# A change to a kernel

A Trainium2 kernel in raw Bass. Each change is traced through the code before it is run; then its result is given, and at the end why.

## The inputs

From the reference program:

~~~python
kernel_name = 'mk_adaln_d1_jaxref_r8_3ce4e8'
_drawn_inputs = setup_inputs
def setup_inputs(seed: int=0):
    np.random.seed(seed)
    _w = jnp.asarray
    def _L0_attn_setup():
        import jax, jax.numpy as jnp
        import numpy as np
        B, S, D = (4, 256, 128)
        H = 16
        HD = D // H
        key = jax.random.key(seed)
        ks = jax.random.split(key, 5)
        x = jax.random.normal(ks[0], (B, S, D), dtype=jnp.float32)
        w_qkv = jax.random.normal(ks[1], (3 * D, D), dtype=jnp.float32) * (1.0 / np.sqrt(D))
        b_qkv = jax.random.normal(ks[2], (3 * D,), dtype=jnp.float32) * 0.01
        w_out = jax.random.normal(ks[3], (D, D), dtype=jnp.float32) * (1.0 / np.sqrt(D))
        b_out = jax.random.normal(ks[4], (D,), dtype=jnp.float32) * 0.01
        return {'x': x, 'w_qkv': w_qkv, 'b_qkv': b_qkv, 'w_out': w_out, 'b_out': b_out}
    _L0_attn_in = _L0_attn_setup()
    def _L0_ffn_setup():
        import jax, jax.numpy as jnp
        import numpy as np
        import math
        DMODEL = 128
        DFF = 512
        NUM_EXPERTS = 8
        TOPK = 2
        CAP_FACTOR = 1.25
        EPS = 1.1920929e-07
        def _trunc_normal(key, shape, fan_in, scale=1.0):
            std = scale * (1.0 / fan_in) ** 0.5
            return jax.random.truncated_normal(key, -2.0, 2.0, shape, jnp.float32) * std
        key = jax.random.key(seed)
        ks = jax.random.split(key, 5)
        return {'x': jax.random.normal(ks[0], (2, 256, DMODEL), jnp.float32), 'router_weight': _trunc_normal(ks[1], (NUM_EXPERTS, DMODEL), DMODEL), 'ff_pre_act_weight': _trunc_normal(ks[2], (NUM_EXPERTS, DFF, DMODEL), DMODEL), 'gate_weight': _trunc_normal(ks[3], (NUM_EXPERTS, DFF, DMODEL), DMODEL), 'ff_post_act_weight': _trunc_normal(ks[4], (NUM_EXPERTS, DMODEL, DFF), DFF)}
    _L0_ffn_in = _L0_ffn_setup()
    _L0_c = _w((lambda *s: np.random.randn(*s).astype(np.float32) * 0.05)(4, 128))
    _L0_wmod = _w((lambda *s: np.random.randn(*s).astype(np.float32) * 0.05)(128, 6 * 128) * 128 ** (-0.5))
    _d = {'L0_attn_x': _L0_attn_in['x'], 'L0_attn_w_qkv': _L0_attn_in['w_qkv'], 'L0_attn_b_qkv': _L0_attn_in['b_qkv'], 'L0_attn_w_out': _L0_attn_in['w_out'], 'L0_attn_b_out': _L0_attn_in['b_out'], 'L0_ffn_router_weight': _L0_ffn_in['router_weight'], 'L0_ffn_ff_pre_act_weight': _L0_ffn_in['ff_pre_act_weight'], 'L0_ffn_gate_weight': _L0_ffn_in['gate_weight'], 'L0_ffn_ff_post_act_weight': _L0_ffn_in['ff_post_act_weight'], 'L0_c': _L0_c, 'L0_wmod': _L0_wmod}
    _x0 = _d['L0_attn_x']
    _d['L0_attn_x'] = jax.random.normal(jax.random.fold_in(jax.random.key(seed), 1), (4, 1024, 128), dtype=_x0.dtype)
    del _x0
    return _d
def setup_inputs(seed=0):
    import zlib
    import numpy as np
    out = dict(_drawn_inputs(seed))
    spreads = {}
    factors = {'L0_attn_b_qkv': 8.0, 'L0_attn_b_out': 8.0}
    for name, (base, spread) in spreads.items():
        noise = np.random.default_rng([zlib.crc32(name.encode()), seed]).standard_normal(out[name].shape)
        drawn = base * np.exp(spread * noise) if base else spread * noise
        out[name] = jnp.asarray(drawn.astype(out[name].dtype))
    for name, factor in factors.items():
        out[name] = (out[name] * factor).astype(out[name].dtype)
    return out
~~~

## The kernel

This version passes the check below. Parts that the changes do not touch are left out, as marked.

~~~python
from contextlib import ExitStack
import concourse.bass as bass
from concourse import mybir
ALU = mybir.AluOpType
ACT = mybir.ActivationFunctionType
F32 = mybir.dt.float32
BF16 = mybir.dt.bfloat16
F32R = mybir.dt.float32r
I32 = mybir.dt.int32
AX = mybir.AxisListType
P = 128
NB, S, D = 4, 1024, 128
H, HD = 16, 8
GH = 4
NG = H // GH
NN = NB * NG
T = NB * S
NT = T // P
BT = S // P
NE, F = 8, 512
CAP = 1280
SLOTS = NE * CAP
# ... lines 23 to 25 left out
ROW = D + 2
EPS_LN = 1e-5
EPS = 1.1920929e-07
NEG = -1e30
FAR = 1048576.0
# ... lines 31 to 54 left out
NK = len(KUNITS)
NKU = GH * NK
NP = 4
PACE = [0, 3, 5, 7, 9, 11, 13, 16]
# ... lines 59 to 78 left out
    slots = []
# ... lines 80 to 87 left out
RINGS = [[ring(mix, m) for m in range(NG)] for mix in (False, True)]
# ... lines 89 to 91 left out
def build(nc, x, wqkvT, bqkv, bv, woT, bout, rT, w1T, wgT, w2T, cT, wmod, out):
    with ExitStack() as ctx:
# ... lines 94 to 110 left out
        identf = sb("identf", [P, P])
# ... lines 112 to 114 left out
        before = sb("before", [P, P], BF16)
        onesb = sb("onesb", [P, P], BF16)
# ... lines 117 to 139 left out
        more_rooms = [sb(f"room{i}", [P, 3072]) for i in range(2)]
        rw = sb("rw", [P, 3, BT])
# ... lines 142 to 149 left out
        rstd2 = [sb(f"rstd2{i}", [P, 4]) for i in range(2)]
        yc = [ys[:, i * 512:i * 512 + 512].rearrange("p (t d) -> p t d", t=4) for i in range(2)]
# ... lines 152 to 157 stand in the diff
        m1b, smb, first1b, first2b = (topb[:, i, :] for i in range(4))
        maskbb = sb("maskbb", [P, NE, BT], BF16)
        scanb, exclb, rankb, overb = (sb(f"{n}", [P, NE, BT]) for n in ("scanb", "exclb", "rankb", "overb"))
        used = sb("used", [P, NE])
        shift = sb("shift", [P, NE])
        idxb = sb("idxb", [P, 2, BT], I32)
        oh1, oh2 = sb("oh1", [P, NT, NE]), sb("oh2", [P, NT, NE])
        small = sb("small", [P, 11, NT])
        sm, pm1, pm2, w1s, w2s, keep1, keep2, kw1, kw2, slot1, slot2 = (small[:, i, :] for i in range(11))
# ... lines 167 to 169 left out
        rev = sb("rev", [P, 2, NE])
# ... lines 171 to 176 left out
        onesf = sb("onesf", [P, NE * NT])
# ... lines 178 to 195 left out
        def rt(by_expert=False):
# ... lines 197 to 215 left out
        psum = ctx.enter_context(nc.psum_tensor("psum", [P, 8, 512], F32))
# ... lines 217 to 231 left out
        q_scores, maxed, k_scores, exped, masked = (
            sem(n) for n in ("q_scores", "maxed", "k_scores", "exped", "masked"))
        pv_done, o_copied, oT_mm, o_rec, o_norm = (
            sem(n) for n in ("pv_done", "o_copied", "oT_mm", "o_rec", "o_norm"))
# ... lines 236 to 239 left out
        n2_stats, n2_aggr, n2_step, rstd2_ready, h2_step, h2_ready, h2_kept, h2T_mm, h2T_ready = (
            sem(n) for n in ("n2_stats", "n2_aggr", "n2_step", "rstd2_ready", "h2_step", "h2_ready", "h2_kept",
                             "h2T_mm", "h2T_ready"))
        logit_mm, logit_ready, route_step, lg_shifted, exp_l, chosen, prefix_mm, prefix_read, idx_ready, scattered = (
            sem(n) for n in ("logit_mm", "logit_ready", "route_step", "lg_shifted", "exp_l", "chosen", "prefix_mm",
                             "prefix_read", "idx_ready", "scattered"))
        last_norm = sem("last_norm")
# ... lines 247 to 263 left out
        gated, row_weights = (sem(n) for n in ("gated", "row_weights"))
# ... lines 265 to 268 left out
        KB = [4, 5, 7]
        PV, MISC = 6, 7
        def bank_of(mix, m, user):
            return KB[RINGS[mix][m].index(user) % 3]
# ... lines 273 to 391 left out
        def _(pool):
# ... lines 393 to 449 left out
            nc.gpsimd.iota(rev_i[:, 1, :], pattern=[[CAP, NE]], base=0, channel_multiplier=0).then_inc(iotas, 1)
            nc.gpsimd.memset(onesf[:], 1.0).then_inc(iotas, 1)
            nc.gpsimd.memset(used[:], 0.0).then_inc(iotas, 1)
            nc.gpsimd.memset(small[:], 1.0).then_inc(iotas, 1)
            nc.gpsimd.iota(dests[:], pattern=[[0, 2], [P, NT]], base=0, channel_multiplier=1).then_inc(dest_ready, 1)
# ... lines 455 to 471 left out
            def add_bias(b):
                for half in range(2):
                    xv = xs[:, bass.ds(b * BT + 4 * half, 4), :]
                    nc.gpsimd.tensor_tensor(xv, xv, gab[:, bass.ds(b, 1), :].to_broadcast([P, 4, D]),
                                            ALU.add).then_inc(bias_in, 1)
            def second_deviation(b, half):
# ... lines 478 to 483 stand in the diff
                h = rows[:, 0, 4 * half:4 * half + 4, 0:D]
                nc.gpsimd.tensor_tensor(h, xs[:, bass.ds(c * 4, 4), :],
                                        mv2[half][:, :, 0:1].to_broadcast([P, 4, D]), ALU.subtract
# ... lines 487 to 491 left out
            def second_scale(b, half):
# ... lines 493 to 496 left out
                nc.gpsimd.tensor_tensor(h, h, modrow[:, bass.ds(b, 1), 2, :].to_broadcast([P, 4, D]), ALU.mult
                                        ).then_inc(h2_step, 1)
                pool.wait_ge(h2_step, c * 3 + 3)
                pool.sem_inc(pool_waited, 1)
                nc.gpsimd.tensor_tensor(h, h, modrow[:, bass.ds(b, 1), 1, :].to_broadcast([P, 4, D]), ALU.add
# ... lines 502 to 532 stand in the diff
                    if MASKED[kind]:
                        pool.wait_ge(exped, n * NKU + GH * kind + GH)
                        pool.sem_inc(pool_waited, 1)
                        done = [p for p in KUNITS[kind] if diagonal(p)]
                        for piece in done:
                            col = piece[4]
                            v = probs[(m + kind) % NP][:, :, col:col + P]
                            ins = nc.gpsimd.affine_select(out=v, in_=v, compare_op=ALU.is_ge, fill=0.0, base=0,
                                                          pattern=[[0, GH], [1, P]], channel_multiplier=-1)
                        ins.then_inc(masked, 1)
# ... lines 543 to 558 left out
                    if kind == 2:
                        if mix and m == 2:
                            row_dests(b - 1)
                            for half in range(2):
                                keep_rows(b - 1, half)
                    if mix and m == 2 and kind == 4:
                        pool.wait_ge(gate_inverse, NB)
                        scale_x1(b - 1, 0)
                    if mix and m == 2 and kind == 5:
# ... lines 568 to 579 stand in the diff
                for m in range(NG):
# ... lines 581 to 603 stand in the diff
            with pool.If(again > 0):
                pool.wait_ge(redo_idx, 3)
                for b in range(NB):
# ... lines 607 to 611 left out
                    nc.gpsimd.tensor_copy(rows[:, :, :, D + 1:ROW].rearrange("p k t r -> p k (t r)"),
                                          small[:, 7:9, b * BT:b * BT + BT]).then_inc(redo_rows, 1)
# ... lines 614 to 648 left out
        def _(pe):
# ... lines 650 to 710 left out
            def query_unit(n, buf, u, fresh):
                if not fresh:
                    pe.wait_ge(maxed, n * NQU + u - 1)
                for e in (1, 0):
                    mm = query_rest(buf, u, e, query_piece(buf, u, e, 0))
# ... lines 716 to 731 left out
            def value_products(m, kind, pieces):
                for k, (kb, qc, q0, w, col) in pieces:
                    for h in range(GH):
                        mm = nc.tensor.matmul(psum[32 * h:32 * h + 32, PV, q0:q0 + w], vst[m % 2][:, kb, h, :],
# ... lines 736 to 738 left out
            def values(n, m, kind):
                if MASKED[kind]:
                    pe.wait_ge(masked, n * NMASK + masks_before(kind) + 1)
                else:
                    pe.wait_ge(exped, n * NKU + GH * kind + GH)
                value_products(m, kind, value_pieces(kind)).then_inc(pv_done, 1)
            def turn(count, chunk, bank):
                pe.wait_ge(o_copied, count)
                for i in range(4):
                    mm = nc.tensor.transpose(psum[:, bank, i * P:i * P + P], osb[chunk][:, i * P:i * P + P], identf[:])
                mm.then_inc(oT_mm, 1)
            def turn_y(b, half, bank):
                pe.wait_ge(o_norm, (b + 1) * (2 * NG) - 1 + half)
                for i in range(4):
                    mm = nc.tensor.transpose(psum[:, bank, i * P:i * P + P], yc[half][:, i, :], identf[:])
                mm.then_inc(yT_mm, 1)
            def project_out(b, half, bank):
                pe.wait_ge(yT_ready, b * 2 + half + 1)
                for i in range(4):
                    mm = nc.tensor.matmul(psum[:, bank, i * P:i * P + P], yT[half][:, i * P:i * P + P],
                                          wog[:, bass.ds(b, 1), :].rearrange("p b d -> p (b d)"),
                                          start=True, stop=True)
# ... lines 761 to 781 stand in the diff
                p = b - 1
                pe.wait_ge(m_rows, n * 32 + 32)
                pe.wait_ge(v_staged, n + 5)
                slots = RINGS[mix][m]
                def absent(user):
                    return user == "none" or (user == "late_out" and first) or (user == "maxima" and more == 0)
                def take(user):
                    i = slots.index(user)
                    j = i - 3
                    while j >= 0 and absent(slots[j]):
                        j -= 3
                    if j < 0:
                        if not first:
                            pe.wait_ge(exped, n * NKU + j + 1)
                    elif isinstance(slots[j], int):
                        pe.wait_ge(exped, n * NKU + slots[j] + 1)
                    elif slots[j] == "late_out":
                        pe.wait_ge(o_norm, 2 * n)
                    elif slots[j] == "early_out":
                        pe.wait_ge(o_norm, 2 * n + 1)
                    elif slots[j] == "maxima":
                        pe.wait_ge(mT_copied, n + 2)
                    elif slots[j] in ("heads0", "heads1"):
                        pe.wait_ge(yT_ready, p * 2 + 1 + (slots[j] == "heads1"))
                    elif slots[j] in ("added0", "added1"):
                        pe.wait_ge(x1_ready, p * 2 + 1 + (slots[j] == "added1"))
                    elif slots[j] in ("rows0", "rows1"):
                        pe.wait_ge(h2T_ready, p * 2 + 1 + (slots[j] == "rows1"))
                    elif slots[j] == "logits":
                        pe.wait_ge(logit_ready, p + 1)
                    else:
                        assert slots[j] == "prefix"
                        pe.wait_ge(prefix_read, p + 1)
                    return KB[i % 3]
                for s in range(NKU):
# ... lines 817 to 822 left out
                    bank = take(s)
# ... lines 824 to 839 left out
                    if mix and m == 1 and s in (3, 13):
                        half = int(s == 13)
                        project_out(p, half, take(f"added{half}"))
                    if mix and m == 1 and s == 27:
                        turn_h2(p, 0, take("rows0"))
# ... lines 845 to 859 stand in the diff
                        after(pe, o_copied, 2 * n)
                    if s == 21:
# ... lines 862 to 883 left out
                for m in range(NG):
                    group(b, m, False, 2, True)
# ... lines 886 to 903 stand in the diff
                with pe.Fori(0, 30) as i:
                    pe.wait_ge(bis_part, i + 1)
                    nc.tensor.matmul(psum[:, 0, 0:NE], onesb[:], part8[:], start=True, stop=True).then_inc(bis_count, 1)
                pe.wait_ge(above_part, 1)
                nc.tensor.matmul(psum[:, 3, 0:NE], onesb[:], part8[:], start=True, stop=True).then_inc(above_mm, 1)
# ... lines 909 to 914 left out
            def turn_rows(e, q, n):
# ... lines 916 to 920 left out
                for i in range(ns):
                    mm = nc.tensor.transpose(psum[:, n % 2, i * P:i * P + P], xr[q][:, s0 + i, 0:D], identf[:])
                mm.then_inc(rT_mm, 1)
            def split_product(out_ap, left, right):
                for i, (a, b) in enumerate(((0, 0), (0, 1), (1, 0))):
                    mm = nc.tensor.matmul(out_ap, left[a], right[b], start=i == 0, stop=i == 2)
                return mm
            def up(e, q, n):
                s0, ns = CH[n]
                for f in range(FC):
                    k = (e * 3 + n) * FC + f
                    for j, read, done in ((1, silu_ready, gate_mm), (0, hid_ready, up_mm)):
                        after(pe, read, k - 1)
                        c = j * F + f * P
                        mm = split_product(psum[:, 2 + 2 * (f % 2) + j, 0:ns * P],
# ... lines 936 to 938 left out
            def down(e, q, n, par):
# ... lines 940 to 942 left out
                for i in range(ns):
                    for f in range(FC):
                        c = 2 * F + f * D
                        mm = nc.tensor.matmul(psum[:, 6 + par, i * P:i * P + P], hid[par][:, f, i * P:i * P + P],
# ... lines 947 to 982 left out
        def _(act):
# ... lines 984 to 1024 left out
            def out_copy(count, chunk, turned):
                act.wait_ge(pv_done, count)
                after(act, oT_mm, turned)
                nc.scalar.activation(osb[chunk][:], psum[:, PV, :], ACT.Copy).then_inc(o_copied, 1)
            def y_out(b, half, bank):
                act.wait_ge(yT_mm, b * 2 + half + 1)
                nc.scalar.activation(yT[half][:], psum[:, bank, :], ACT.Copy).then_inc(yT_ready, 1)
# ... lines 1032 to 1041 stand in the diff
                    kind, h = divmod(s, GH)
                    if h == 0:
# ... lines 1044 to 1047 left out
                    act.wait_ge(k_scores, n * NKU + s + 1)
                    nc.scalar.activation(probs[(m + kind) % NP][:, h, :], psum[:, bank_of(mix, m, s), :],
                                         ACT.Exp, scale=SCALE).then_inc(exped, 1)
# ... lines 1051 to 1054 left out
                    if mix and m == 0 and s in (18, 28):
                        y_out(b - 1, s // 28, bank_of(mix, m, f"heads{s // 28}"))
                    if mix and m == 1 and s == 28:
                        h2_out(b - 1, 0, bank_of(mix, m, "rows0"))
# ... lines 1059 to 1067 stand in the diff
            for b in range(1, NB - 1):
                for m in range(NG):
                    group(b, m, False, False, True)
# ... lines 1071 to 1087 stand in the diff
                nc.scalar.activation(x_h[q][:, s0 * P:(s0 + ns) * P], psum[:, n % 2, 0:ns * P], ACT.Copy
                                     ).then_inc(x_high, 1)
# ... lines 1090 to 1139 left out
        def _(dve):
# ... lines 1141 to 1219 left out
            def maximum(n, u):
                dve.wait_ge(q_scores, n * NQU + u + 1)
                hp, kind = divmod(u, len(QUNITS))
                for i, k0, w, col, part in QUNITS[kind]:
                    ins = nc.vector.tensor_reduce(mx[:, part, :, hp, i],
                                                  psum[:, QB[u % 2]:QB[u % 2] + 2, col:col + w], AX.X, ALU.max)
                ins.then_inc(maxed, 1)
            def negated_parts(n, first):
# ... lines 1228 to 1239 left out
                nc.vector.scalar_tensor_tensor(out=res, in0=top, scalar=-1.0, in1=high,
                                               op0=ALU.mult, op1=ALU.subtract).then_inc(m_step, 1)
# ... lines 1242 to 1244 left out
                nc.vector.tensor_tensor(low, res, mid, ALU.subtract).then_inc(m_step, 1)
            def normed(count, m, chunk, bank):
                dve.wait_ge(oT_mm, count)
                o = psum[:, bank, :].rearrange("p (t h d) -> p t h d", t=4, h=GH)
                nc.vector.reciprocal(rec[:].unsqueeze(3), o[:, :, :, HD:HD + 1]).then_inc(o_rec, 1)
                dve.wait_ge(o_rec, count)
                nc.vector.tensor_tensor(
# ... lines 1252 to 1258 stand in the diff
                dve.wait_ge(proj_mm, c + 1)
                xv = xs[:, bass.ds(c * 4, 4), :]
                nc.vector.tensor_tensor(xv, psum[:, bank, :].rearrange("p (t d) -> p t d", t=4), xv,
                                        ALU.add).then_inc(x1_ready, 1)
            def second_stats(b, half):
                c = b * 2 + half
                dve.wait_ge(x1_ready, c + 1)
                dve.sem_inc(dve_waited, 1)
                for i in range(4):
                    ins = nc.vector.bn_stats(stats2[half][:, i, :], xs[:, bass.ds(c * 4 + i, 1), :])
                ins.then_inc(n2_stats, 1)
            def second_aggregates(b, half):
                c = b * 2 + half
                dve.wait_ge(n2_stats, c + 1)
                dve.sem_inc(dve_waited, 1)
                for i in range(4):
                    ins = nc.vector.bn_aggr(mv2[half][:, i, :], stats2[half][:, i, :])
                ins.then_inc(n2_aggr, 1)
# ... lines 1277 to 1359 stand in the diff
                for s in range(NKU):
                    for u in range(NQU):
                        if QSTEP[u] == s and more > 0:
                            maximum(n + 1, u)
                        if QSTEP[u] == s - NKU and more > 1:
                            maximum(n + 2, u)
                    if s == NSTEP and more > 0:
                        negated_parts(n + 1, False)
# ... lines 1368 to 1374 stand in the diff
                        normed(n * 2, (m - 1) % NG, 1, bank_of(mix, m, "late_out"))
                    if s == 21:
# ... lines 1377 to 1379 left out
                    if mix and m == 1 and s in (3, 13):
                        add_attention(p, s // 13, bank_of(mix, m, f"added{s // 13}"))
                    if mix and m == 1 and s in (5, 15):
                        second_stats(p, s // 15)
# ... lines 1384 to 1396 stand in the diff
            dve.wait_ge(iotas, 5)
            for i in range(2):
                nc.vector.tensor_copy(rev[:, i, :], rev_i[:, i, :]).then_inc(rev_ready, 1)
# ... lines 1400 to 1405 left out
            for b in range(1, NB - 1):
                for m in range(NG):
# ... lines 1408 to 1423 stand in the diff
                                                  rstd2[half][:, i:i + 1], ALU.subtract, ALU.mult)
                ins.then_inc(last_norm, 1)
                dve.wait_ge(last_norm, 2 * half + 1)
                nc.vector.tensor_tensor(h, h, modrow[:, b:b + 1, 2, :].to_broadcast([P, 4, D]), ALU.mult
                                        ).then_inc(last_norm, 1)
# ... lines 1429 to 1440 stand in the diff
                ins.then_inc(last_step, 1)
                dve.wait_ge(last_step, last_steps[0])
            finish(nc.vector.tensor_scalar(acc[:], used[:], float(CAP), None, ALU.is_gt))
            nc.vector.tensor_reduce(redo[:], acc[:], AX.X, ALU.max).then_inc(redo_ready, 1)
            redo_steps = [0]
            def again_then(ins):
                redo_steps[0] += 1
                ins.then_inc(redo_step, 1)
# ... lines 1449 to 1452 left out
            def prefix(k):
                dve.wait_ge(redo_prefix_mm, k + 1)
                tot = psum[:, 1 + k, 256:512]
                flat = [v.rearrange("p e t -> p (e t)") for v in (scan1, excl, rank)]
# ... lines 1457 to 1581 left out
    rows = np.concatenate([order, D + order, np.arange(2 * D, 3 * D)])
# ... lines 1583 to 1604 left out
~~~

## The check

Each version is built for the chip and then run in the instruction-level simulator with its race detector on. The run must end, and the outputs must be finite and agree with the reference within bounds. A version can fail by a data race, a semaphore race, a deadlock, NaN or inf, wrong values, a read of memory that it has not written, or a refusal by the build. The simulator fills memory that was never written with NaN and refuses most reads of bytes that still belong to an earlier tile.

## Change 1, to the kernel above

~~~diff
--- before.py
+++ after.py
@@ -152,6 +152,7 @@
         yT = hT
         h2T = [xn[i][:].rearrange("p t d -> p (t d)") for i in range(2)]
         rows = early[:, 3072:3072 + 2 * BT * ROW].rearrange("p (k t r) -> p k t r", k=2, t=BT)
+        last_rows = more_rooms[0][:, 0:2 * BT * ROW].rearrange("p (k t r) -> p k t r", k=2, t=BT)
         dests = sb("dests", [P, 2, NT], I32)
         lg, pr, eqb, tvb = (sb(f"{n}", [P, BT, NE]) for n in ("lg", "pr", "eqb", "tvb"))
         topb = sb("topb", [P, 4, BT])
@@ -478,6 +479,8 @@
                 pool.wait_ge(n2_step, b * 2 + half + 1)
                 nc.gpsimd.tensor_tensor(rstd2[half][:], vpe2[half][:], mhalf[:, 0:4], ALU.pow
                                         ).then_inc(rstd2_ready, 1)
+            def rows_of(b):
+                return last_rows if b == NB - 1 else rows
             def second_norm(b, half):
                 c = b * 2 + half
                 second_deviation(b, half)
@@ -502,31 +505,31 @@
                                         ).then_inc(h2_ready, 1)
             def keep_rows(b, half):
                 c = b * 2 + half
-                h = rows[:, 0, 4 * half:4 * half + 4, 0:D]
+                h = rows_of(b)[:, 0, 4 * half:4 * half + 4, 0:D]
                 pool.wait_ge(h2_ready, c + 1)
                 pool.sem_inc(pool_waited, 1)
-                nc.gpsimd.tensor_copy(rows[:, 1, 4 * half:4 * half + 4, 0:D], h).then_inc(h2_kept, 1)
+                nc.gpsimd.tensor_copy(rows_of(b)[:, 1, 4 * half:4 * half + 4, 0:D], h).then_inc(h2_kept, 1)
                 nc.gpsimd.tensor_copy(kept_rows[:, bass.ds(c * 4, 4), :], h).then_inc(h2_kept, 1)
             def scale_x1(b, half):
                 xv = xs[:, bass.ds(b * BT + 4 * half, 4), :]
                 nc.gpsimd.tensor_tensor(xv, xv, rgate[:, bass.ds(b, 1), :].to_broadcast([P, 4, D]),
                                         ALU.mult).then_inc(x1_scaled, 1)
             def row_dests(b):
-                nc.gpsimd.tensor_copy(rows[:, :, :, D:D + 1].bitcast(I32).rearrange("p k t r -> p k (t r)"),
+                nc.gpsimd.tensor_copy(rows_of(b)[:, :, :, D:D + 1].bitcast(I32).rearrange("p k t r -> p k (t r)"),
                                       dests[:, :, bass.ds(b * BT, BT)]).then_inc(dest_in, 1)
-            def scatter_ready(b):
-                pool.wait_ge(row_weights, b + 1)
-                pool.wait_ge(idx_ready, b * 2 + 2)
-                pool.wait_ge(h2_kept, b * 4 + 4)
+            def scatter_ready(b, route, halves):
+                pool.wait_ge(row_weights, route + 1)
+                pool.wait_ge(idx_ready, route * 2 + 2)
+                pool.wait_ge(h2_kept, halves * 2)
                 pool.wait_ge(dest_in, b + 1)
                 pool.wait_ge(filled, 16 * NG)
                 pool.sem_inc(pool_waited, 1)
-            def scatter_rows(first, last):
+            def scatter_rows(b, first, last):
                 for i in range(first, last):
                     t, k = divmod(i, 2)
                     nc.gpsimd.indirect_dma_start(
                         slot_rows, bass.IndirectOffsetOnAxis(ap=idxb[:, k, t:t + 1], axis=0),
-                        rows[:, k, t, :], None, bounds_check=SLOTS - 1, oob_is_err=False).then_inc(scattered, 16)
+                        rows_of(b)[:, k, t, :], None, bounds_check=SLOTS - 1, oob_is_err=False).then_inc(scattered, 16)
             def group(b, m, last, mix):
                 n = b * NG + m
                 for kind in range(NK):
@@ -568,12 +571,14 @@
                         scale_x1(b - 1, 1)
                     if mix and m == 3:
                         if kind == 2:
-                            scatter_ready(b - 1)
+                            scatter_ready(b - 1, b - 1, b * 2)
                         if kind >= 2:
                             if not MASKED[kind]:
                                 pool.wait_ge(exped, n * NKU + GH * kind + GH)
                                 pool.sem_inc(pool_waited, 1)
-                            scatter_rows(PACE[kind - 2], PACE[kind - 1])
+                            scatter_rows(b - 1, PACE[kind - 2], PACE[kind - 1])
+                        if last and kind == 7:
+                            second_deviation(NB - 1, 0)
             for m in range(NG):
                 group(0, m, False, False)
             for b in range(1, NB - 1):
@@ -581,23 +586,22 @@
                     group(b, m, False, True)
             for m in range(NG):
                 group(NB - 1, m, m == NG - 1, True)
-            pool.wait_ge(scattered, (NB - 1) * (32 * BT))
             row_dests(NB - 1)
-            for half in range(2):
-                second_deviation(NB - 1, half)
-            for half in range(2):
-                keep_rows(NB - 1, half)
+            keep_rows(NB - 1, 0)
             def low_weights(e, q):
                 pool.wait_ge(w_high, e + 1)
                 pool.sem_inc(pool_waited, 1)
                 nc.gpsimd.tensor_tensor(w_l[q][:], w_raw[q][:, 0:2 * F], w_h[q][:].bitcast(F32), ALU.subtract).then_inc(w_low, 1)
-            for q in range(2):
-                low_weights(q, q)
-            for half in range(2):
-                pool.wait_ge(last_norm, 1 + 2 * half)
-                scale_x1(NB - 1, half)
-            scatter_ready(NB - 1)
-            scatter_rows(0, 2 * BT)
+            low_weights(0, 0)
+            second_deviation(NB - 1, 1)
+            keep_rows(NB - 1, 1)
+            scale_x1(NB - 1, 0)
+            scatter_ready(NB - 1, NB - 1, NB * 2 - 1)
+            scatter_rows(NB - 1, 0, BT)
+            scatter_ready(NB - 1, NB, NB * 2)
+            scatter_rows(NB - 1, BT, 2 * BT)
+            scale_x1(NB - 1, 1)
+            low_weights(1, 1)
             pool.wait_ge(redo_ready, 1)
             again = pool.value_load(redo[0:1, 0:1], min_val=0, max_val=1)
             pool.wait_ge(scattered, NB * 32 * BT)
@@ -761,21 +765,23 @@
                 mm.then_inc(proj_mm, 1)
             def turn_h2(b, half, bank):
                 pe.wait_ge(h2_ready, b * 2 + half + 1)
+                source = last_rows if b == NB - 1 else rows
                 for i in range(4):
-                    mm = nc.tensor.transpose(psum[:, bank, i * P:i * P + P], rows[:, 0, 4 * half + i, 0:D], identf[:])
+                    mm = nc.tensor.transpose(psum[:, bank, i * P:i * P + P], source[:, 0, 4 * half + i, 0:D], identf[:])
                 mm.then_inc(h2T_mm, 1)
-            def route_logits(b, bank):
-                pe.wait_ge(h2T_ready, b * 2 + 2)
-                for t in range(BT):
-                    half, i = divmod(t, 4)
-                    mm = nc.tensor.matmul(psum[:, bank, t * NE:t * NE + NE], h2T[half][:, i * P:i * P + P],
+            def route_logits(t0, nt, bank):
+                pe.wait_ge(h2T_ready, (t0 + nt) // 4)
+                for k in range(nt):
+                    half, i = divmod((t0 + k) % BT, 4)
+                    mm = nc.tensor.matmul(psum[:, bank, k * NE:k * NE + NE], h2T[half][:, i * P:i * P + P],
                                           rT_s[:], start=True, stop=True)
                 mm.then_inc(logit_mm, 1)
-            def prefix_counts(b, bank):
-                pe.wait_ge(chosen, b + 1)
-                m = maskbb[:].rearrange("p e t -> p (e t)")
-                nc.tensor.matmul(psum[:, bank, 0:64], before[:], m, start=True, stop=True)
-                nc.tensor.matmul(psum[:, bank, 64:128], onesb[:], m, start=True, stop=True).then_inc(prefix_mm, 1)
+            def prefix_counts(route, t0, nt, bank):
+                pe.wait_ge(chosen, route + 1)
+                l0, n = t0 % BT, nt * NE
+                m = maskbb[:].rearrange("p e t -> p (e t)")[:, l0 * NE:l0 * NE + n]
+                nc.tensor.matmul(psum[:, bank, 0:n], before[:], m, start=True, stop=True)
+                nc.tensor.matmul(psum[:, bank, n:2 * n], onesb[:], m, start=True, stop=True).then_inc(prefix_mm, 1)
             def group(b, m, first, more, mix):
                 n = b * NG + m
                 nxt = (m + 1) % NG
@@ -845,15 +851,19 @@
                     if mix and m == 2 and s == 7:
                         turn_h2(p, 1, take("rows1"))
                     if mix and m == 2 and s == 15:
-                        route_logits(p, take("logits"))
+                        route_logits(p * BT, BT, take("logits"))
                     if mix and m == 3 and s == 7:
-                        prefix_counts(p, take("prefix"))
+                        prefix_counts(p, p * BT, BT, take("prefix"))
                     if s == 11 and not first:
                         turn(2 * n, 1, take("late_out"))
                     if s == 21:
                         turn(2 * n + 1, 0, take("early_out"))
                     if s == MSTEP and more > 0:
                         max_rows(n + 1, take("maxima"))
+                    if n == NN - 1 and s == 24:
+                        turn_y(b, 0, 0)
+                    if n == NN - 1 and s == 27:
+                        project_out(b, 0, 1)
                     if s == 5 and not first:
                         values(n - 1, m + 3, 8)
                     if s == 9:
@@ -886,18 +896,16 @@
             for m in range(NG):
                 group(NB - 1, m, False, min(2, NG - 1 - m), True)
             values(NN - 1, NG - 1, 8)
+            turn_h2(NB - 1, 0, 2)
             pe.wait_ge(exped, NN * NKU)
             turn(2 * NN, 1, MISC)
-            pe.wait_ge(o_norm, 2 * NN)
-            pe.wait_ge(exped, NN * NKU)
-            for half in range(2):
-                turn_y(NB - 1, half, half)
-            for half in range(2):
-                project_out(NB - 1, half, 2 + half)
-            for half in range(2):
-                turn_h2(NB - 1, half, 4 + half)
-            route_logits(NB - 1, PV)
-            prefix_counts(NB - 1, MISC)
+            route_logits(NT - BT, 4, 3)
+            turn_y(NB - 1, 1, 0)
+            project_out(NB - 1, 1, 1)
+            prefix_counts(NB - 1, NT - BT, 4, KB[0])
+            turn_h2(NB - 1, 1, KB[1])
+            route_logits(NT - 4, 4, PV)
+            prefix_counts(NB, NT - 4, 4, 2)
             pe.wait_ge(redo_ready, 1)
             again = pe.value_load(redo[0:1, 0:1], min_val=0, max_val=1)
             with pe.If(again > 0):
@@ -1032,10 +1040,10 @@
             def h2_out(b, half, bank):
                 act.wait_ge(h2T_mm, b * 2 + half + 1)
                 nc.scalar.activation(h2T[half], psum[:, bank, :], ACT.Copy).then_inc(h2T_ready, 1)
-            def logits_exp(b):
-                act.wait_ge(lg_shifted, b + 1)
+            def logits_exp(route, l0, nt):
+                act.wait_ge(lg_shifted, route + 1)
                 act.sem_inc(act_waited, 1)
-                nc.scalar.activation(lg[:], lg[:], ACT.Exp).then_inc(exp_l, 1)
+                nc.scalar.activation(lg[:, l0:l0 + nt, :], lg[:, l0:l0 + nt, :], ACT.Exp).then_inc(exp_l, 1)
             def group(b, m, first, last, mix):
                 n = b * NG + m
                 for s in range(NKU):
@@ -1059,9 +1067,11 @@
                     if mix and m == 2 and s == 8:
                         h2_out(b - 1, 1, bank_of(mix, m, "rows1"))
                     if mix and m == 2 and s == 20:
-                        logits_exp(b - 1)
+                        logits_exp(b - 1, 0, BT)
                     if s == MSTEP and not last:
                         max_copy(n + 1, bank_of(mix, m, "maxima"))
+                    if last and s == 25:
+                        y_out(b, 0, 0)
             max_copy(0, MISC)
             for m in range(NG):
                 group(0, m, m == 0, False, False)
@@ -1071,17 +1081,17 @@
             for m in range(NG):
                 group(NB - 1, m, False, m == NG - 1, True)
             out_copy(NN * NK, 1, NN * 2 - 2)
-            for half in range(2):
-                y_out(NB - 1, half, half)
+            h2_out(NB - 1, 0, 2)
             def high_weights(e, q, k):
                 act.wait_ge(weights_in[q], k * 32 + 32)
                 act.sem_inc(act_waited, 1)
                 nc.scalar.activation(w_h[q][:], w_raw[q][:, 0:2 * F], ACT.Copy).then_inc(w_high, 1)
-            for q in range(2):
-                high_weights(q, q, 0)
-            for half in range(2):
-                h2_out(NB - 1, half, 4 + half)
-            logits_exp(NB - 1)
+            y_out(NB - 1, 1, 0)
+            logits_exp(NB - 1, 0, 4)
+            high_weights(0, 0, 0)
+            h2_out(NB - 1, 1, KB[1])
+            logits_exp(NB, 4, 4)
+            high_weights(1, 1, 0)
             def high_rows(e, q, n):
                 s0, ns = CH[n]
                 act.wait_ge(rT_mm, e * 3 + n + 1)
@@ -1252,7 +1262,6 @@
                     yc[chunk][:, :, 32 * m:32 * m + 32].rearrange("p t (h d) -> p t h d", h=GH),
                     o[:, :, :, 0:HD], rec[:].unsqueeze(3).to_broadcast([P, 4, GH, HD]),
                     ALU.mult).then_inc(o_norm, 1)
-            rev_b = rev[:, 0:1, :].to_broadcast([P, BT, NE])
             def add_attention(b, half, bank):
                 c = b * 2 + half
                 dve.wait_ge(bias_in, c + 1)
@@ -1277,83 +1286,88 @@
                 dve.wait_ge(n2_aggr, c + 1)
                 nc.vector.tensor_scalar(vpe2[half][:], mv2[half][:, :, 1], EPS_LN, None, ALU.add
                                         ).then_inc(n2_step, 1)
-            STEPS = 33
             steps = [0]
-            def then(b, ins):
+            def then(ins):
                 steps[0] += 1
                 ins.then_inc(route_step, 1)
-                dve.wait_ge(route_step, b * STEPS + steps[0])
-            def te(v, t=BT):
+                dve.wait_ge(route_step, steps[0])
+            def te(v, t):
                 return v.unsqueeze(2).to_broadcast([P, t, NE])
             def perm(v):
                 return v.rearrange("p e t -> p t e")
-            def shifted_logits(b, bank):
-                steps[0] = 0
-                dve.wait_ge(logit_mm, b + 1)
-                nc.vector.tensor_copy(lg[:], psum[:, bank, 0:BT * NE].rearrange("p (t e) -> p t e", t=BT)
+            def rev_b(nt):
+                return rev[:, 0:1, :].to_broadcast([P, nt, NE])
+            def by_expert(v, l0, nt):
+                flat = v[:].rearrange("p e t -> p (e t)")[:, l0 * NE:(l0 + nt) * NE]
+                return flat, flat.rearrange("p (e t) -> p e t", e=NE)
+            def shifted_logits(route, t0, nt, bank):
+                w = slice(t0 % BT, t0 % BT + nt)
+                dve.wait_ge(logit_mm, route + 1)
+                nc.vector.tensor_copy(lg[:, w, :], psum[:, bank, 0:nt * NE].rearrange("p (t e) -> p t e", t=nt)
                                       ).then_inc(logit_ready, 1)
-                dve.wait_ge(logit_ready, b + 1)
-                then(b, nc.vector.tensor_reduce(m1b, lg[:], AX.X, ALU.max))
-                nc.vector.tensor_tensor(lg[:], lg[:], te(m1b), ALU.subtract).then_inc(lg_shifted, 1)
-            def first_choice(b):
-                dve.wait_ge(exp_l, b + 1)
-                then(b, nc.vector.tensor_reduce(smb, lg[:], AX.X, ALU.add))
-                then(b, nc.vector.reciprocal(smb, smb))
-                then(b, nc.vector.tensor_tensor(pr[:], lg[:], te(smb), ALU.mult))
-                pm = pm1[:, bass.ds(b * BT, BT)]
-                then(b, nc.vector.tensor_reduce(pm, pr[:], AX.X, ALU.max))
-                then(b, nc.vector.tensor_tensor(eqb[:], pr[:], te(pm), ALU.is_equal))
-                then(b, nc.vector.tensor_tensor(tvb[:], eqb[:], rev_b, ALU.mult))
-                then(b, nc.vector.tensor_reduce(first1b, tvb[:], AX.X, ALU.max))
-                then(b, nc.vector.tensor_tensor(oh1[:, bass.ds(b * BT, BT), :], rev_b, te(first1b), ALU.is_equal))
-            def second_choice(b):
-                pm = pm2[:, bass.ds(b * BT, BT)]
-                one, two = (v[:, bass.ds(b * BT, BT), :] for v in (oh1, oh2))
-                then(b, nc.vector.scalar_tensor_tensor(out=pr[:], in0=one, scalar=-2.0, in1=pr[:], op0=ALU.mult,
-                                                       op1=ALU.add))
-                then(b, nc.vector.tensor_reduce(pm, pr[:], AX.X, ALU.max))
-                then(b, nc.vector.tensor_tensor(eqb[:], pr[:], te(pm), ALU.is_equal))
-                then(b, nc.vector.tensor_tensor(tvb[:], eqb[:], rev_b, ALU.mult))
-                then(b, nc.vector.tensor_reduce(first2b, tvb[:], AX.X, ALU.max))
-                then(b, nc.vector.tensor_tensor(two, rev_b, te(first2b), ALU.is_equal))
-                nc.vector.tensor_tensor(perm(maskbb[:]), one, two, ALU.add).then_inc(chosen, 1)
-            def weights(b):
-                pm = small[:, 1:3, bass.ds(b * BT, BT)]
-                total, share = rw[:, 0, :], rw[:, 1:3, :]
-                wide = total.unsqueeze(1).to_broadcast([P, 2, BT])
-                then(b, nc.vector.tensor_tensor(total, pm1[:, bass.ds(b * BT, BT)], pm2[:, bass.ds(b * BT, BT)],
-                                                ALU.add))
-                then(b, nc.vector.tensor_scalar(total, total, EPS, None, ALU.max))
-                then(b, nc.vector.reciprocal(total, total))
-                then(b, nc.vector.tensor_tensor(share, pm, wide, ALU.mult))
-                then(b, nc.vector.tensor_tensor(total, rw[:, 1, :], rw[:, 2, :], ALU.add))
-                then(b, nc.vector.tensor_scalar(total, total, EPS, None, ALU.max))
-                then(b, nc.vector.reciprocal(total, total))
-                nc.vector.tensor_tensor(rows[:, :, :, D + 1:ROW].rearrange("p k t r -> p k (t r)"), share, wide,
+                dve.wait_ge(logit_ready, route + 1)
+                then(nc.vector.tensor_reduce(m1b[:, w], lg[:, w, :], AX.X, ALU.max))
+                nc.vector.tensor_tensor(lg[:, w, :], lg[:, w, :], te(m1b[:, w], nt), ALU.subtract).then_inc(lg_shifted, 1)
+            def first_choice(route, t0, nt):
+                w = slice(t0 % BT, t0 % BT + nt)
+                one, share, eq_, tv = oh1[:, t0:t0 + nt, :], pr[:, w, :], eqb[:, w, :], tvb[:, w, :]
+                total, first, pm = smb[:, w], first1b[:, w], pm1[:, t0:t0 + nt]
+                dve.wait_ge(exp_l, route + 1)
+                then(nc.vector.tensor_reduce(total, lg[:, w, :], AX.X, ALU.add))
+                then(nc.vector.reciprocal(total, total))
+                then(nc.vector.tensor_tensor(share, lg[:, w, :], te(total, nt), ALU.mult))
+                then(nc.vector.tensor_reduce(pm, share, AX.X, ALU.max))
+                then(nc.vector.tensor_tensor(eq_, share, te(pm, nt), ALU.is_equal))
+                then(nc.vector.tensor_tensor(tv, eq_, rev_b(nt), ALU.mult))
+                then(nc.vector.tensor_reduce(first, tv, AX.X, ALU.max))
+                then(nc.vector.tensor_tensor(one, rev_b(nt), te(first, nt), ALU.is_equal))
+            def second_choice(t0, nt):
+                w = slice(t0 % BT, t0 % BT + nt)
+                one, two = (v[:, t0:t0 + nt, :] for v in (oh1, oh2))
+                share, eq_, tv, first, pm = pr[:, w, :], eqb[:, w, :], tvb[:, w, :], first2b[:, w], pm2[:, t0:t0 + nt]
+                then(nc.vector.scalar_tensor_tensor(out=share, in0=one, scalar=-2.0, in1=share, op0=ALU.mult,
+                                                    op1=ALU.add))
+                then(nc.vector.tensor_reduce(pm, share, AX.X, ALU.max))
+                then(nc.vector.tensor_tensor(eq_, share, te(pm, nt), ALU.is_equal))
+                then(nc.vector.tensor_tensor(tv, eq_, rev_b(nt), ALU.mult))
+                then(nc.vector.tensor_reduce(first, tv, AX.X, ALU.max))
+                then(nc.vector.tensor_tensor(two, rev_b(nt), te(first, nt), ALU.is_equal))
+                nc.vector.tensor_tensor(perm(by_expert(maskbb, t0 % BT, nt)[1]), one, two, ALU.add).then_inc(chosen, 1)
+            def weights(t0, nt, to):
+                w = slice(t0 % BT, t0 % BT + nt)
+                total, share = rw[:, 0, w], rw[:, 1:3, w]
+                wide = total.unsqueeze(1).to_broadcast([P, 2, nt])
+                then(nc.vector.tensor_tensor(total, pm1[:, t0:t0 + nt], pm2[:, t0:t0 + nt], ALU.add))
+                then(nc.vector.tensor_scalar(total, total, EPS, None, ALU.max))
+                then(nc.vector.reciprocal(total, total))
+                then(nc.vector.tensor_tensor(share, small[:, 1:3, t0:t0 + nt], wide, ALU.mult))
+                then(nc.vector.tensor_tensor(total, rw[:, 1, w], rw[:, 2, w], ALU.add))
+                then(nc.vector.tensor_scalar(total, total, EPS, None, ALU.max))
+                then(nc.vector.reciprocal(total, total))
+                nc.vector.tensor_tensor(to[:, :, w, D + 1:ROW].rearrange("p k t r -> p k (t r)"), share, wide,
                                         ALU.mult).then_inc(row_weights, 1)
-            def ranks(b, bank):
-                weights(b)
-                dve.wait_ge(prefix_mm, b + 1)
-                flat = [v[:].rearrange("p e t -> p (e t)") for v in (scanb, exclb, rankb)]
-                tot = psum[:, bank, 64:128]
-                then(b, nc.vector.tensor_tensor_scan(flat[0], onesf[:, 0:64], tot, 0.0, ALU.mult, ALU.add))
-                then(b, nc.vector.tensor_tensor(flat[1], flat[0], tot, ALU.subtract))
-                nc.vector.tensor_tensor(flat[2], psum[:, bank, 0:64], flat[1], ALU.add).then_inc(prefix_read, 1)
-                then(b, nc.vector.tensor_tensor(shift[:], used[:], exclb[:, :, 0], ALU.subtract))
-                dve.wait_ge(prefix_read, b + 1)
-                then(b, nc.vector.tensor_tensor(rankb[:], rankb[:],
-                                                shift[:].unsqueeze(2).to_broadcast([P, NE, BT]), ALU.add))
-                nc.vector.tensor_tensor(used[:], shift[:], scanb[:, :, BT - 1], ALU.add)
-            def slots(b):
-                then(b, nc.vector.tensor_scalar(overb[:], rankb[:], float(CAP), FAR, ALU.is_ge, ALU.mult))
-                then(b, nc.vector.tensor_tensor(overb[:], overb[:], rankb[:], ALU.add))
-                then(b, nc.vector.tensor_tensor(overb[:], overb[:],
-                                                rev[:, 1, :].unsqueeze(2).to_broadcast([P, NE, BT]), ALU.add))
-                for k, (oh, tmp, sl) in enumerate(((oh1, eqb, first1b), (oh2, tvb, first2b))):
-                    then(b, nc.vector.tensor_tensor(tmp[:], oh[:, bass.ds(b * BT, BT), :], perm(overb[:]), ALU.mult))
-                    then(b, nc.vector.tensor_reduce(sl, tmp[:], AX.X, ALU.add))
-                    nc.vector.tensor_copy(idxb[:, k, :], sl).then_inc(idx_ready, 1)
-                assert steps[0] == STEPS
+            def ranks(route, nt, bank):
+                dve.wait_ge(prefix_mm, route + 1)
+                n = nt * NE
+                (scan, scan3), (excl_, excl3), (rank_, rank3) = (by_expert(v, 0, nt) for v in (scanb, exclb, rankb))
+                tot = psum[:, bank, n:2 * n]
+                then(nc.vector.tensor_tensor_scan(scan, onesf[:, 0:n], tot, 0.0, ALU.mult, ALU.add))
+                then(nc.vector.tensor_tensor(excl_, scan, tot, ALU.subtract))
+                nc.vector.tensor_tensor(rank_, psum[:, bank, 0:n], excl_, ALU.add).then_inc(prefix_read, 1)
+                then(nc.vector.tensor_tensor(shift[:], used[:], excl3[:, :, 0], ALU.subtract))
+                dve.wait_ge(prefix_read, route + 1)
+                then(nc.vector.tensor_tensor(rank3, rank3, shift[:].unsqueeze(2).to_broadcast([P, NE, nt]), ALU.add))
+                then(nc.vector.tensor_tensor(used[:], shift[:], scan3[:, :, nt - 1], ALU.add))
+            def slots(t0, nt):
+                w = slice(t0 % BT, t0 % BT + nt)
+                rank3, over3 = (by_expert(v, 0, nt)[1] for v in (rankb, overb))
+                then(nc.vector.tensor_scalar(over3, rank3, float(CAP), FAR, ALU.is_ge, ALU.mult))
+                then(nc.vector.tensor_tensor(over3, over3, rank3, ALU.add))
+                then(nc.vector.tensor_tensor(over3, over3, rev[:, 1, :].unsqueeze(2).to_broadcast([P, NE, nt]), ALU.add))
+                for k, (oh, tmp, sl) in enumerate(((oh1, eqb[:, w, :], first1b[:, w]), (oh2, tvb[:, w, :], first2b[:, w]))):
+                    then(nc.vector.tensor_tensor(tmp, oh[:, t0:t0 + nt, :], perm(over3), ALU.mult))
+                    then(nc.vector.tensor_reduce(sl, tmp, AX.X, ALU.add))
+                    nc.vector.tensor_copy(idxb[:, k, w], sl).then_inc(idx_ready, 1)
             def group(b, m, first, more, mix):
                 n = b * NG + m
                 p = b - 1
@@ -1368,7 +1382,8 @@
                     if not mix and s == 17:
                         nc.vector.reciprocal(rgate[:, m, :], modrow[:, m, 3, :]).then_inc(gate_inverse, 1)
                     if mix and m == 3 and s == 7:
-                        ranks(p, bank_of(mix, m, "prefix"))
+                        weights(p * BT, BT, rows)
+                        ranks(p, BT, bank_of(mix, m, "prefix"))
                     if s == 11 and not first:
                         if mix and m == 1:
                             dve.wait_ge(yT_mm, p * 2 + 2)
@@ -1384,13 +1399,13 @@
                     if mix and m == 1 and s in (7, 17):
                         second_aggregates(p, s // 17)
                     if mix and m == 2 and s == 15:
-                        shifted_logits(p, bank_of(mix, m, "logits"))
+                        shifted_logits(p, p * BT, BT, bank_of(mix, m, "logits"))
                     if mix and m == 2 and s == 24:
-                        first_choice(p)
+                        first_choice(p, p * BT, BT)
                     if mix and m == 3 and s == 2:
-                        second_choice(p)
+                        second_choice(p * BT, BT)
                     if mix and m == 3 and s == 9:
-                        slots(p)
+                        slots(p * BT, BT)
             for u in range(NQU):
                 maximum(0, u)
             negated_parts(0, True)
@@ -1408,16 +1423,10 @@
                     group(b, m, False, 2, True)
             for m in range(NG):
                 group(NB - 1, m, False, min(2, NG - 1 - m), True)
-            normed(NN * 2, NG - 1, 1, MISC)
             b = NB - 1
-            for half in range(2):
-                add_attention(b, half, 2 + half)
-            for half in range(2):
-                second_stats(b, half)
-                second_aggregates(b, half)
-            for half in range(2):
+            def last_normed(half):
                 c = b * 2 + half
-                h = rows[:, 0, 4 * half:4 * half + 4, 0:D]
+                h = last_rows[:, 0, 4 * half:4 * half + 4, 0:D]
                 dve.wait_ge(rstd2_ready, c + 1)
                 for i in range(4):
                     ins = nc.vector.tensor_scalar(h[:, i, :], xs[:, c * 4 + i, :], mv2[half][:, i, 0:1],
@@ -1429,12 +1438,28 @@
                 dve.wait_ge(last_norm, 2 * half + 2)
                 nc.vector.tensor_tensor(h, h, modrow[:, b:b + 1, 1, :].to_broadcast([P, 4, D]), ALU.add
                                         ).then_inc(h2_ready, 1)
-            shifted_logits(b, PV)
-            first_choice(b)
-            second_choice(b)
-            ranks(b, MISC)
-            dve.wait_ge(prefix_mm, NB)
-            slots(b)
+            first, second = NT - BT, NT - 4
+            add_attention(b, 0, 1)
+            second_stats(b, 0)
+            second_aggregates(b, 0)
+            last_normed(0)
+            normed(NN * 2, NG - 1, 1, MISC)
+            shifted_logits(b, first, 4, 3)
+            first_choice(b, first, 4)
+            second_choice(first, 4)
+            add_attention(b, 1, 1)
+            second_stats(b, 1)
+            second_aggregates(b, 1)
+            weights(first, 4, last_rows)
+            last_normed(1)
+            ranks(b, 4, KB[0])
+            slots(first, 4)
+            shifted_logits(NB, second, 4, PV)
+            first_choice(NB, second, 4)
+            second_choice(second, 4)
+            weights(second, 4, last_rows)
+            ranks(NB, 4, 2)
+            slots(second, 4)
             last_steps = [0]
             def finish(ins):
                 last_steps[0] += 1
~~~

### Trace

1. The diff, in order.
- Names: `last_rows` is a view of `more_rooms[0]`, columns 0 to 2080 of 3072.
- Pool helpers: `rows_of(b)` picks `last_rows` for batch 3. `keep_rows`, `row_dests` and `scatter_rows` use it. `scatter_ready` takes `route` and `halves`.
- Pool group 15: `second_deviation(NB - 1, 0)` is added at kind 7.
- Pool tail: `pool.wait_ge(scattered, (NB - 1) * (32 * BT))` and both `last_norm` waits are removed. Batch 3 is scattered in two halves, and `low_weights(1, 1)` comes last.
- PE: `route_logits` and `prefix_counts` take tile ranges. `turn_y(b, 0, 0)` runs at s 24 and `project_out(b, 0, 1)` at s 27. The tail is reordered over banks 0 to 7.
- ACT: `logits_exp` takes a slice, `y_out(b, 0, 0)` runs at s 25, and the tail is reordered.
- DVE: routing takes ranges, `route_step` counts without reset, and the tail is split by halves.

2. Who writes `last_rows` before its first read? Columns 0:D of k=0 come from `last_normed`, k=1 from `keep_rows`, column D from `row_dests`, and column D+1 from `weights(first, 4, last_rows)` and `weights(second, 4, last_rows)`. Scatter items 0..7 are t 0..3, covered by the first weights; items 8..15 are t 4..7, covered by the second. Every byte has a writer. The other users of `room0` lie in left-out lines, so nothing is concluded from them.

3. Do the counts of `scatter_ready` match? For batch 2 in group 15: `h2_kept` >= b*2*2 = 12, the old value. In the tail, route 3 needs `row_weights` 4, `idx_ready` 8, `h2_kept` 14; `keep_rows(3, 0)` brings 12 to 14. Route 4 needs 5, 10 and 16; the second `weights`, `slots` and `keep_rows` give exactly these. `scattered` ends at 1024, as waited.

4. Does the early half deadlock? `turn_y(b, 0, 0)` waits `o_norm` 4*8-1 = 31, the early `normed` of group 15 at s 21. ACT copies at s 25, PE projects at s 27 on `yT_ready` 7, DVE adds after its loop. Pool at kind 7 waits `n2_step` 7. Could PE s 27 (kind 6) need Pool's kind 8 mask? The kind 8 values stand after the group, and kind 7's mask is issued before the new call. No cycle there.

5. Tail order. DVE `last_normed(0)` raises `h2_ready` to 7; PE `turn_h2` into bank 2; ACT `out_copy` then `h2_out`; PE `turn(32)`; DVE `normed(32)`, `shifted_logits(3)`. PE `turn_y(1)` needs `o_norm` 32, ACT `y_out(1)` follows, then `logits_exp(3)`, giving `exp_l` 4. PE `project_out(1)` precedes its wait for `chosen` 4. Pool's `low_weights(0, 0)` needs `w_high` 1, which ACT issues after `logits_exp(3)`; then `second_deviation(3, 1)` releases `last_normed(1)`. Route 4 follows. The chain ends.

6. PSUM. Bank 0 is reused by `turn_y(1)` after PE waited `yT_ready` 7 inside `project_out(0)`. Bank 1 is reused after `h2_ready` 7, which is later than `x1_ready` 7. Bank 2 is reused for prefix 4 after `h2T_ready` 7. Banks 4 and 5 follow `exped` at its full count; PV follows `o_copied` 32. `start=True` on columns 0:32 and then 32:64 clears only bits, as the Trainium skill says in PSUM — Partial Sum Buffer, so the first product's data stays. No VectorE operation takes two PSUM inputs.

7. Do the half routes rank rightly? `by_expert(maskbb, 0, 4)` is flat 0:32 and offset 4 gives flat 32:64, each expert-major with four tiles. The scan covers 32 columns, `excl3[:, :, 0]` is the count before an expert, and `used` becomes shift + `scan3[:, :, 3]`. The second half continues from that. `then` now closes `used` as well. Steps per route: 1+8+6+7+5+7 = 34, cumulative, with matching waits.

8. Removed `last_norm` waits: can `scale_x1(3, 0)` overwrite `xs` under a DVE read? It follows `keep_rows(3, 1)`, whose wait for `h2_ready` 8 comes after both halves' normalisation of `xs`. The same line covers half 1.

9. Removed `scattered` >= 768 wait: which memory did it protect? `rows` moved to `last_rows`, so row sources of batch 2 are safe. The indirect DMAs also read `ap=idxb[:, k, t:t + 1]`, and `idxb` was not doubled. Batch 2's items 13, 14 and 15 are issued at kind 8 of group 15, after the new `second_deviation(3, 0)`, and read t 6 and 7. All 16 read some column of `idxb`.

10. The next writer is DVE, `nc.vector.tensor_copy(idxb[:, k, w], sl)` in `slots(first, 4)` for columns 0:4, then `slots(second, 4)` for 4:8. Formerly Pool waited `scattered` 768 before `second_deviation(3, ...)`, so `rstd2_ready` carried the completion to DVE. Now the path to DVE in its tail is `bias_in`, `rstd2_ready` 7 and 8, `oT_mm`, `exp_l`, `prefix_mm`, `proj_mm` and `logit_mm`. None of their producers in the printed tail waits on `scattered`; the only remaining printed wait stands after the last scatter.

11. Does Pool program order close it? The indirect DMA is issued before the `pow` that raises `rstd2_ready` 8. The Trainium skill (DMA: Bandwidth & Descriptors) names the completion semaphore as the ordering a kernel has over a DMA. It also says Q7 cores compute the descriptors, so indices may be consumed at generation, before the `pow`. Whether the detector holds the index read until completion is not shown. By completion semaphore alone, the read of `idxb` and the DVE overwrite are unordered.

12. Weighing. Counts, banks, values and progress all close. What stands open is the `idxb` reuse of steps 9 to 11: its removed wait has no replacement, though early index consumption could hide it. The unseen tenants of `room0` would fail in the same way. A data race on `idxb` is the likeliest failure, with a pass nearly as likely.

Verdict before the run: it fails with a data race (chance of passing: 49 in 100).

### Result

The version failed with a data race.

~~~text
RaceCondition: Single-core race (core 0)
WRITE(idxb) without proper synchronization with prior op READ(idxb) that updates scattered to 528, but this WRITE only waited on scattered >= 512.
Prior Instruction I-1154 :  PL DMACopy out=[dt.float32@slot_rows_set:[[130, 10240], [1, 130]]] in=[dt.float32@early_set+3072:[[5152, 128], [1, 130]], dt.int32@idxb_set:[[16, 128], [1, 1]], R[Pool_val_10239_1152]] queue=qPoolDynamic mode=Copy oob_is_err=False cce_op=AluOpType.bypass single_packet=False ant_dge_precooked=False  update:S[scattered]+=16
Current Instruction I-11625 : DVE TensorCopy wait:S[route_step]>=134 out=[dt.int32@idxb_set:[[16, 128], [1, 4]]] in=[dt.float32@topb_set+16:[[32, 128], [1, 4]]]  update:S[idx_ready]++1
~~~

## Trying a fix

Steps 9 to 11 found this. `scattered` to 528 is batch 2's item 0 reading `idxb`; the DVE write with `route_step` >= 134 is `slots(first, 4)`, covered only to 512. DVE needs 768 before that write; waiting there leaves Pool's early second-half work free.

~~~diff
--- before.py
+++ after.py
@@ -1454,4 +1454,5 @@
             last_normed(1)
             ranks(b, 4, KB[0])
+            dve.wait_ge(scattered, (NB - 1) * (32 * BT))
             slots(first, 4)
             shifted_logits(NB, second, 4, PV)
~~~

The count 768 covers all sixteen batch 2 scatters, so both half writes of `idxb` follow their reads. Pool issues them before the `pow` that `last_normed(1)` awaits, so no cycle arises. Batch 3's increments follow `idx_ready` 8, hence this wait. The second half writes columns 4:8, which the first eight scatters do not read. The chief risk is another hidden fault, likely among the unseen tenants of `room0`. Chance of passing: 77 in 100.

The patched version passed the check.

The run confirms the ordering in the simulator; the patched version was not run on a chip. The patch cures the fault and keeps the halves and `last_rows`. It gives up the overlap of batch 2's remaining scatters with the arithmetic of `slots(first, 4)` before its index copies; waiting just before the first copy would spare that. The forecast's risk about `room0` was a guess at left-out lines, and no such fault showed.

## Why change 1 failed

The rule comes from the message: the checker holds an indirect DMA's index read until its `scattered` update, so the next write of `idxb` has to wait for that completion. Before the change, Pool's wait for 768 did this through `rstd2_ready`. The Trainium skill (DMA: Bandwidth & Descriptors) names completion as the ordering; whether a chip could still read the indices so late is unclear.

The trace in hindsight. The verdict named the failure that came, at nearly even odds. Steps 9 and 10 decided it: `idxb` not doubled, written again in `slots(first, 4)`, and no printed route from `scattered` 768 to DVE. The deciding steps hold, and so do the counts of 34 steps per route and 12, 14 and 16 for `h2_kept`.

Step 11's "indices may be consumed at generation" was left open; the message settles it for the checker, which counts the read until completion, and leaves the chip open. Step 12's "unseen tenants of `room0`" rested on left-out lines; the patched version passes without touching `last_rows`, so the simulator finds no fault there. The inherited 512 likely comes from a wait among left-out lines.

To carry over. When a buffer is given a second copy so that a DMA completion wait can be dropped, list every operand those DMAs read, the index tile of an indirect DMA included, and find what now orders each one's next write.
